# A change to a kernel

A Trainium2 kernel in Tile. Each change is traced through the code before it is run; then its result is given, and at the end why.

## The inputs

From the reference program:

~~~python
kernel_name = 'mk_conv_attn_hybrid_d2_conv_nchw384_2a8d00'
~~~

The reference program's inputs, by name, type and shape:

~~~text
x: float32 [8, 384, 32, 32]
L0_conv_qkv_w: float32 [384, 1152]
L0_conv_qkv_b: float32 [1152]
L0_conv_proj_w: float32 [384, 384]
L0_conv_proj_b: float32 [384]
L0_conv_mlp_w1: float32 [2, 192]
L0_conv_mlp_b1: float32 [192]
L0_conv_mlp_w2: float32 [192, 8]
L0_conv_mlp_b2: float32 [8]
L1_attn_qkv_w: float32 [1152, 384]
L1_attn_proj_w: float32 [384, 384]
L1_attn_proj_b: float32 [384]
L1_ffn_W1: float32 [1536, 384]
L1_ffn_b1: float32 [1536]
L1_ffn_W2: float32 [384, 1536]
L1_ffn_b2: float32 [384]
~~~

## The kernel

This version passes the check below. Parts that the changes do not touch are left out, as marked.

~~~python
from contextlib import ExitStack
import concourse.bass as bass
import concourse.tile as tile
from concourse import bass_isa, mybir
from concourse._compat import with_exitstack
from concourse.bass import ts
from concourse.masks import make_identity
F32 = mybir.dt.float32
F32R = mybir.dt.float32r
AF = mybir.ActivationFunctionType
ALU = mybir.AluOpType
AX = mybir.AxisListType
PSUM = bass.MemoryType.PSUM
DRAM = bass.MemoryType.DRAM
P = 128
QP = P // 2
B, C, IH, IW = 8, 384, 32, 32
N = IH * IW
KC = C // P
MT = N // P
HALF = 512
NH = N // HALF
H0, D0 = 8, 48
S0 = 64
# ... lines 25 to 43 left out
CUT = 4096.0
MASK = -4096
INT = mybir.dt.int32
class _Later:
    def __init__(self):
        self.due = []
    def after(self, steps, work):
        self.due.append([steps, work])
    def step(self):
        for d in self.due:
            d[0] -= 1
        ready = [d for d in self.due if d[0] <= 0]
        self.due = [d for d in self.due if d[0] > 0]
        for d in ready:
            d[1]()
# ... lines 59 to 62 left out
    held = []
# ... lines 64 to 69 left out
BLOCKS = [(pair, s) for pair in range(KC) for s in range(2)]
BLOCKS1 = [(0, 1), (0, 0), (1, 1), (2, 1), (1, 0), (2, 0)]
def _masked(nc, out, of):
    nc.vector.tensor_single_scalar(out.bitcast(INT), of.bitcast(INT), MASK, op=ALU.bitwise_and)
def _mixed(nc, out, low, high):
    nc.vector.scalar_tensor_tensor(out, low, -CUT, high, ALU.mult, ALU.add)
def _cut_weights(nc, k, w, tile, there):
    parts = {}
# ... lines 78 to 82 left out
    def high():
        parts[0] = tile("ch")
        _masked(nc, parts[0], w)
        store(0)
    def low():
        parts[1] = tile("cl")
        nc.vector.tensor_sub(parts[1], w, parts[0])
    def mixed():
        parts[2] = tile("cd")
        _mixed(nc, parts[2], parts[1], parts[0])
        store(2)
# ... lines 94 to 97 left out
class _Cut:
# ... lines 99 to 101 left out
        self.slots = [
            t[:, at : at + size] for t in tiles for at in range(0, t.shape[1] - size + 1, size)
        ]
    def load(self, n):
        pair, s = self.blocks[n]
        self.nc.sync.dma_start(
            self.slots[n % len(self.slots)].bitcast(F32),
            self.there[s * KC + pair].rearrange("p i k c -> p (i k c)"),
        )
    def products(self, n, i, out, part):
        w = self.slots[n % len(self.slots)].rearrange("p (i k c) -> p i k c", i=3, k=KC)
        for k in range(KC):
            for h in range(NH):
                self.nc.tensor.matmul(
                    out[:, h], w[:, i, k], part[k][:, ts(h, HALF)],
                    start=(k == 0 and i != 1), stop=(k == KC - 1 and i != 0),
                )
class _Shared:
    def __init__(self, tc, ctx):
        nc = tc.nc
        self.pool = ctx.enter_context(tc.tile_pool(name="s_pool", bufs=1))
        self.ps = ctx.enter_context(tc.tile_pool(name="s_ps", bufs=4, space=PSUM))
# ... lines 124 to 127 left out
    def mm2(self, name):
        return self.ps.tile([P, NH, HALF], F32, tag="p", name=name)
# ... lines 130 to 133 left out
class _Weights:
    def __init__(self, tc, ins, ready, there, shared):
        self.nc, self.ins, self.ready, self.shared = tc.nc, ins, ready, shared
        self.there = there
    def load(self, here, mean):
        self.w = here.rearrange("p (k c) -> p k c", k=KC)
        self.mean = mean
        self.nc.scalar.dma_start(
            self.w, self.ins["L1_attn_qkv_wT"].rearrange("(k p) c -> p k c", p=P)
        )
    def add(self):
        for k in range(1, KC):
            self.nc.gpsimd.tensor_add(self.mean, self.w[:, 0] if k == 1 else self.mean, self.w[:, k])
    def means(self):
        self.sums = []
        for at in range(0, 3 * C, 2 * HALF):
            pm = self.shared.mm2(f"cm{at}")
            n = min(2 * HALF, 3 * C - at)
            for h in range(-(-n // HALF)):
                w = min(HALF, n - h * HALF)
                cols = slice(at + h * HALF, at + h * HALF + w)
                self.nc.tensor.matmul(
                    pm[:, h, :w], self.shared.ones, self.mean[:, cols], start=True, stop=True
                )
            self.sums.append((at, n, pm.rearrange("p h q -> p (h q)")))
    def take(self):
        for at, n, pm in self.sums:
            self.nc.vector.tensor_scalar_mul(self.mean[:, at : at + n], pm[:, :n], 1.0 / C)
    def subtract(self, k):
        self.nc.gpsimd.tensor_sub(self.w[:, k], self.w[:, k], self.mean)
    def heads(self, k):
        nc = self.nc
        w = self.w[:, k, 0 : 2 * C].rearrange("p (h d) -> p h d", d=D1)
        hm = self.shared.pool.tile([P, 2 * H1], F32, tag="hm", name=f"hm{k}")
        nc.vector.tensor_reduce(hm, w, AX.X, ALU.add)
        nc.gpsimd.tensor_scalar(hm, hm, 1.0 / D1, 1.0, ALU.mult, ALU.mult)
# ... lines 170 to 173 left out
        at = k * 3 * C
# ... lines 175 to 177 left out
class _Start:
    def __init__(self, tc, ready, x1, shared):
        self.nc, self.ready, self.x1, self.shared = tc.nc, ready, x1, shared
    def load_weights(self):
        w = self.shared.weights("wqkv")
        self.nc.sync.dma_start(w, self.ready)
        self.wqkv = w.rearrange("p (k c) -> p k c", k=KC)
    def load_image(self):
        self.image = self.shared.image("bx0")
        self.nc.sync.dma_start(self.image, self.x1[0].rearrange("(k p) n -> p k n", p=P))
def _layer0(tc, ins, x1, sums, shared, weights, beside):
# ... lines 189 to 191 left out
    kept = keep.enter_context(tc.tile_pool(name="a_kept", bufs=1, side="right"))
    with ExitStack() as ctx:
        const = ctx.enter_context(tc.tile_pool(name="a_const", bufs=1))
        qkp = ctx.enter_context(tc.tile_pool(name="a_qk", bufs=NP0))
        ep = ctx.enter_context(tc.tile_pool(name="a_e", bufs=9))
        small = ctx.enter_context(tc.tile_pool(name="a_small", bufs=2))
        dram = keep.enter_context(tc.tile_pool(name="a_dram", bufs=2, space=DRAM))
        mm2 = shared.mm2
        rsqrt = shared.rsqrt
        def etile(name, shape=(P, N), dtype=F32):
            return ep.tile(list(shape), dtype, tag="e", name=name)
        def flat2(t):
            return t.rearrange("p h q -> p (h q)")
        later = _Later()
        over = kept.tile([P, 1], F32, tag="over", name="over")
        nc.gpsimd.memset(over, -1.0)
        SP = S0 - D0
        v = const.tile([P, MT, H0, S0], F32, tag="v", name="v")
# ... lines 210 to 214 left out
        rel = etile("rel")
        w1 = const.tile([P, HID], F32, tag="w1", name="w1")
        b1 = const.tile([HC, 2], F32, tag="b1", name="b1")
        w2 = const.tile([HC, 2, QT], F32, tag="w2", name="w2")
        b2 = const.tile([P, 1], F32, tag="b2", name="b2")
# ... lines 220 to 234 left out
        table = dram.tile([H0, NREL], F32, tag="table", name="table", bufs=1)
        def load(b):
            t = shared.image(f"xn{b}")
            for k in range(KC):
                nc.sync.dma_start(t[:, k], x[b, ts(k, P)].rearrange("p h w -> p (h w)"))
            return t
        first = load(0)
        grow = const.tile([P, H0, GW, IW], F32, tag="grow", name="grow")
        assert FR == S0 - D0
        whole = shared.weights("w0")
        plain, spare = whole[:, 0 : KC * 2 * C], whole[:, KC * 2 * C : KC * 2 * C + 2 * C]
        wqk = plain.rearrange("p (k s h d) -> p k s h d", k=KC, s=2, d=S0)
        wv = const.tile([P, KC, C], F32, tag="wv", name="wv")
        bq = const.tile([P, NF0], F32, tag="bq", name="bq")
        bqk = const.tile([P, 2, NF0], F32, tag="bqk", name="bqk")
        bv = const.tile([P, C], F32, tag="bv", name="bv")
# ... lines 251 to 264 left out
        def place_weights_qk():
            whole = 2 * NF0 * D0
            for s in range(2):
                nc.vector.tensor_copy(
                    wqk[:, :, s, :, 0:D0],
                    raw[:, :, s, 0:whole].rearrange("p k (h d) -> p k h d", d=D0),
                )
                for j in range(2):
                    at = whole + j * D0
                    nc.vector.tensor_copy(
                        wqk[:, :, s, j::2, D0:S0],
                        raw[:, :, s, at : at + D0].rearrange("p k (c d) -> p k c d", d=FR),
                    )
        def load_bias_qk():
            with nc.allow_non_contiguous_dma(reason="a bias, once"):
                for j in range(2):
                    for row, n, at, step in (
                        (j * S0, D0, j * D0, 2 * D0),
                        (j * S0 + D0, FR, (2 * NF0 + j) * D0, FR),
                    ):
                        for s in range(2):
                            nc.sync.dma_start(
                                bqk[row : row + n, s],
                                bass.AP(
                                    qkv_b.tensor, qkv_b.offset + s * C + at, [[1, n], [step, NF0]]
                                ),
                            )
        def load_weights_v_out():
            nc.sync.dma_start(wv, qkv_w[:, 2 * C : 3 * C].rearrange("(k p) c -> p k c", p=P))
            nc.sync.dma_start(bv, qkv_b[2 * C : 3 * C].partition_broadcast(P))
            pw = ins["L0_conv_proj_w"]
            for j in range(2):
                last = (2 * NF0 + j) * D0
                for row, n, at, step in (
                    (j * S0 + SP, D0, j * D0, 2 * D0),
                    (j * S0, FR, last, FR),
                ):
                    nc.sync.dma_start(
                        wp[row : row + n],
                        bass.AP(
                            pw.tensor, pw.offset + at * C, [[C, n], [step * C, NF0], [1, C]]
                        ),
                    )
                nc.sync.dma_start(wl[j * S0 + SP : (j + 1) * S0], pw[last : last + D0])
# ... lines 309 to 312 left out
        def hidden(r):
            hids = {}
            for k in range(2):
                for a in range(2):
                    ph = mm2(f"ph{r}{k}{a}")
# ... lines 318 to 323 left out
                    hid = etile(f"hid{r}{k}{a}", (HC, 2, HALF))
# ... lines 325 to 330 left out
        tiny = const.tile([P, 2], F32, tag="tiny", name="tiny")
        nc.gpsimd.memset(tiny, 0.0)
        def table_part(r, hids):
            pb = mm2(f"pb{r}")
# ... lines 335 to 340 left out
            part = etile(f"part{r}", (P, HALF))
            nc.vector.tensor_scalar_add(backwards(part[:, HALF - 1 : HALF], HALF), pb[:, 0], b2)
            for g in range(P // QT):
                at = g * QN + r * HALF
                n = min(HALF, NREL - at)
                nc.sync.dma_start(
                    table[:, NREL - at - n : NREL - at],
                    part[g * QT : g * QT + H0, HALF - n : HALF],
                )
        def grow_load(h, c, staged):
            run = (WR - 1) * RW + IW
            wide = oT[:, staged, 0 : WR * RW] if staged else etile(f"wide{h}_{c}", (P, WR * RW))
# ... lines 353 to 359 left out
        def grow_turn(h, c, wide):
            last = (WR - 1) * RW + IW - 1
            turned = backwards(wide[:, last : last + 1], (RW, WR), IW)
            if c % 2 == 0:
                nc.scalar.copy(grow[:, h, ts(c, WR), :], turned)
            else:
                nc.vector.tensor_copy(grow[:, h, ts(c, WR), :], turned)
        def group_norm(b, xn):
            stats = small.tile([P, KC, NH, 6], F32, tag="gst", name=f"gst{b}")
            there = dram.tile([C, NH * 6], F32, tag="there", name=f"there{b}")
            back = dram.tile([C, 2], F32, tag="back", name=f"back{b}")
# ... lines 371 to 374 left out
            def measure(k):
                for h in range(NH):
                    nc.vector.bn_stats(stats[:, k, h, :], xn[:, k, ts(h, HALF)])
# ... lines 378 to 387 left out
            def scatter():
                nc.vector.bn_aggr(mv, gs)
                nc.gpsimd.tensor_scalar(mv[:, 1:2], mv[:, 1:2], 1e-5, 0.0, ALU.add, ALU.add)
                nc.gpsimd.tensor_tensor(mv[:, 1:2], mv[:, 1:2], rsqrt[:GROUPS], ALU.pow)
                nc.gpsimd.tensor_scalar(
                    mv[:, 0:1], mv[:, 0:1], mv[:, 1:2], -1.0, ALU.mult, ALU.mult
# ... lines 394 to 401 left out
            def apply(k):
                if b == 0:
                    nc.vector.tensor_scalar(
                        xn[:, k, :], xn[:, k, :], sc[:, k, 1:2], sc[:, k, 0:1], ALU.mult, ALU.add
                    )
                elif b > 1:
                    nc.gpsimd.tensor_scalar(
                        xn[:, k, :], xn[:, k, :], sc[:, k, 1:2], sc[:, k, 0:1], ALU.mult, ALU.add
                    )
                else:
                    nc.scalar.activation(
                        xn[:, k, :], xn[:, k, :], AF.Identity, scale=sc[:, k, 1:2],
# ... lines 414 to 419 left out
        def project_qk(b, xn):
            qk = {
                pair: qkp.tile([P, 2, N], F32, tag="qk", name=f"qk{b}_{pair}") for pair in range(NP0)
            }
            for pair in range(NF0):
                t = qk[pair]
                for s in range(2):
                    pq = mm2(f"pq{b}_{pair}_{s}")
                    for k in range(KC):
                        for h in range(NH):
                            nc.tensor.matmul(
                                pq[:, h],
                                wqk[:, k, s, 2 * pair : 2 * pair + 2, :].rearrange(
                                    "p h d -> p (h d)"
                                ),
                                xn[:, k, ts(h, HALF)],
                                start=(k == 0), stop=(k == KC - 1),
                            )
                    bias = bqk[:, s, pair : pair + 1]
                    if s == 0:
                        nc.vector.tensor_scalar(
                            t[:, s], flat2(pq), bias, D0**-0.5, ALU.add, ALU.mult
                        )
                    else:
                        nc.scalar.activation(t[:, s], flat2(pq), AF.Identity, bias=bias)
                    later.step()
                for j in range(2):
                    nc.sync.dma_start(
                        qk[NF0][j * S0 + pair * FR : j * S0 + (pair + 1) * FR],
                        t[j * S0 + D0 : (j + 1) * S0],
                    )
# ... lines 451 to 462 stand in the diff
                return self.qk[pair]
            def high(self, k):
# ... lines 465 to 476 stand in the diff
                self.parts[1].append(t)
            def mixed(self, k):
# ... lines 479 to 491 stand in the diff
                    bias=bq[:, pair : pair + 1] if s == 0 else bqk[:, s, pair : pair + 1],
                )
                nc.vector.scalar_tensor_tensor(
                    t, flat2(ps[0]), by * (1.0 + 1.0 / CUT), t, ALU.mult, ALU.add
                )
                last = self.tile(NF0)
                for j in range(2):
                    nc.sync.dma_start(
                        last[j * S0 + pair * FR : j * S0 + (pair + 1) * FR, s],
# ... lines 501 to 508 stand in the diff
                        nc.tensor.matmul(
                            pv[:, i, 0:C], xn[:, k, ts(2 * m2 + i, P)], wv[:, k, :],
                            start=(k == 0), stop=(k == KC - 1),
                        )
                for i in range(2):
                    nc.vector.tensor_add(
                        v[:, 2 * m2 + i, :, SP:S0],
                        pv[:, i, 0:C].rearrange("p (h d) -> p h d", d=D0),
                        bv.rearrange("p (h d) -> p h d", d=D0),
                    )
                later.step()
        acc = {}
        def scores(b, qk, u, weigh):
            pair, h, m2 = u
            s = [mm2(f"s{b}_{pair}_{h}_{m2}_{j}") for j in range(2)]
            for i in range(2):
                for c in range(2):
                    for j in range(2):
                        rows = slice(j * S0, j * S0 + D0)
                        nc.tensor.matmul(
                            s[j][ts(c, QP), i], qk[pair][rows, 1, ts(4 * m2 + 2 * i + c, QP)],
                            qk[pair][rows, 0, ts(h, HALF)], start=True, stop=True,
                        )
            finish = weigh()
            w0 = GW - IH - QROWS * 2 * m2 + h * IH // NH
            es = []
            for j in range(2):
                e = etile(f"e{b}_{pair}_{h}_{m2}_{j}")
                near = grow[:, 2 * pair + j, w0, 0:1]
                nc.vector.tensor_add(
# ... lines 539 to 542 left out
                es.append(e)
# ... lines 544 to 546 left out
        def weigh(b, u, es):
            pair, h, m2 = u
            if m2 == 0:
                acc[b, pair] = mm2(f"o{b}_{pair}_{h}")
            po = acc[b, pair]
            for i in range(2):
                for r in range(2):
                    keys = ts(r, QP)
                    for j in range(2):
                        nc.tensor.matmul(
                            po[ts(j, S0), r], v[keys, 2 * m2 + i, 2 * pair + j, :],
                            es[j][keys, ts(i, HALF)], start=(m2 == 0 and i == 0),
                            stop=(m2 == MT // 2 - 1 and i == 1),
                        )
            if m2 < MT // 2 - 1:
                return None
            o = oT[:, pair, ts(h, HALF)]
            nc.scalar.copy(o, po[:, 0])
# ... lines 565 to 569 left out
        def divide(b, pair):
            o = oT[:, pair]
            sd = dram.tile([2, N], F32, tag="sd", name=f"sd{b}_{pair}")
            rd = dram.tile([2, N], F32, tag="rd", name=f"rd{b}_{pair}")
            mine = sums[:, b, pair]
            inv = kept.tile([P, 2 * N // P], F32, tag="inv", name=f"inv{b}_{pair}", bufs=2)
            for j in range(2):
                nc.sync.dma_start(sd[j : j + 1], oT[j * S0 : j * S0 + 1, pair])
# ... lines 578 to 583 left out
            later.after(2, keep_inverse)
            rb = []
            def spread():
                rb.append(kept.tile([P, N], F32, tag="rb", name=f"rb{b}_{pair}"))
                for j in range(2):
                    nc.sync.dma_start(rb[0][ts(j, S0)], rd[j].partition_broadcast(S0))
                later.after(2, multiply)
            def multiply():
                nc.gpsimd.tensor_mul(o, o, rb[0])
                if b == B - 1:
                    if pair < NF0:
                        for j in range(2):
                            nc.gpsimd.memset(oT[j * S0 : j * S0 + SP, pair], 0.0)
                elif pair == NF0:
                    for c in range(NF0):
                        for j in range(2):
                            row = j * S0 + SP + c * FR
                            nc.sync.dma_start(
                                oT[j * S0 : j * S0 + SP, c], oT[row : row + FR, pair]
                            )
            later.after(2 if pair == NF0 else 3, spread)
        pps = {}
        def products(b, m, pairs):
            if (b, m) not in pps:
                pps[b, m] = mm2(f"pp{b}_{m}")
            for k in pairs:
                for h in range(NH):
                    nc.tensor.matmul(
                        pps[b, m][:, h], (wp[:, k] if k < NF0 else wl)[:, ts(m, P)],
                        oT[:, k, ts(h, HALF)],
                        start=(k == 0), stop=(k == (NF0 if b == B - 1 else NF0 - 1)),
                    )
        def residuals(b, temp):
            res = []
            for m in range(KC):
                res.append(temp(f"res{b}_{m}"))
                nc.sync.dma_start(res[m], x[b, ts(m, P)].rearrange("p h w -> p (h w)"))
            return res
        def project_out(b, res, pairs):
            for m in range(KC):
                products(b, m, pairs)
                nc.vector.scalar_tensor_tensor(
                    res[m], flat2(pps[b, m]), bp[:, m : m + 1], res[m], ALU.add, ALU.add
                )
                nc.sync.dma_start(x1[b][ts(m, P), :], res[m])
        units = [
            (pair, h, m2) for pair in range(NP0) for h in range(NH) for m2 in range(MT // 2)
        ]
        stages = group_norm(0, first)
# ... lines 633 to 642 left out
        later.after(1, lambda: table_part(1, hids[1]))
        nc.scalar.activation(tiny[:, 1:2], tiny[:, 0:1], AF.Exp)
        weights.load(*early)
        for at, work in (
            (2, weights.add), (4, weights.means), (5, weights.take), *(
                (at + k, lambda k=k, work=work: work(k))
                for at, work in ((5, weights.subtract), (7, weights.heads)) for k in range(KC)
            ), (10, weights.store),
        ):
            later.after(at, work)
        parts = [(h, c) for h in range(H0) for c in range(4)]
        waiting = []
        def grow_loads(n, staged=None):
            for _ in range(n):
                part = parts.pop(0)
                waiting.append((*part, grow_load(*part, staged)))
        def grow_turns(n):
            for _ in range(n):
                grow_turn(*waiting.pop(0))
        for i, n in enumerate((3, 3, 3, 2, 2, 1, 1, 1)):
            later.after(i + 4, lambda n=n: grow_turns(n))
            later.after(i + 2, lambda n=n: grow_loads(n))
        for i in range(len(parts) // 2):
            later.after(i + (13 if i < 9 else 12), lambda: grow_turns(1))
            at = 1 + i % NF0 if i < 12 else 2 + i % 2
            later.after(i + 10, lambda at=at: grow_loads(1, at))
        qk = project_qk(0, first)
        project_v(0, first)
        nc.gpsimd.tensor_scalar(bq, bqk[:, 0], D0**-0.5, 1.0, ALU.mult, ALU.mult)
        for k in range(KC):
            stages = _cut_weights(
                nc, k, plain[:, ts(k, 2 * C)],
                lambda name, k=k: (
                    spare if name == "ch" else plain[:, ts(k, 2 * C)] if name == "cl"
                    else cut_tile(f"{name}0{k}")
                ),
                cut,
# ... lines 680 to 685 stand in the diff
                done = held.pop(0) if len(held) == LAG else None
                held.append(
                    (u, scores(b, qk, u, lambda: weigh(b, *done) if done else None))
                )
                if i == (12 if b == 0 else 1) and b + 1 < B:
                    xn = load(b + 1)
                    for at, stage in zip(
                        (5, 6, 7, 10, 13, *((14, 15) if b == 0 else (13, 13))),
                        group_norm(b + 1, xn),
                    ):
                        later.after(at, stage)
                if i == 3 and b > 0:
                    project_out(b - 1, residuals(b - 1, etile), range(NF0))
                if b == B - 1:
                    for at, work in beside:
                        if at == i:
                            work()
                later.step()
                if i == 28 and b == 0:
                    cuts = _Cut(
                        nc, cut, BLOCKS,
                        shared.pool.tile([P, KC * 3 * C], F32R, tag="w", name="wc"),
                    )
                    for n in range(BB):
                        cuts.load(n)
                if b in (1, 2, 3) and i == 12:
                    t = cut_tile(f"cw{b}")
                    weights.load_part(b - 1, t)
                    for at, stage in enumerate(
                        weights.cut(
                            b - 1, t, lambda name, b=b, t=t: t if name == "cl" else cut_tile(f"{name}1{b}")
# ... lines 717 to 726 stand in the diff
                    finish()
            if b + 1 == B:
                while held:
# ... lines 730 to 754 stand in the diff
        later.finish()
    def load_rest(temp):
        rest.extend(residuals(B - 1, temp))
    def finish():
        project_out(B - 1, rest, range(NF0, NP0))
        keep.close()
    rest = []
    return load_rest, finish
def _range_check(tc, sums, flag, temp):
    nc = tc.nc
    every = sums.rearrange("p b n c -> p (b n c)")
    good, bad = [], []
    def over():
        good.append(temp("good"))
        nc.vector.tensor_scalar(good[0], every, 1e-20, None, ALU.is_ge)
    def under():
        nc.vector.tensor_scalar(every, every, 1e30, None, ALU.is_le)
    def worst():
        nc.vector.tensor_scalar(good[0], good[0], -1.0, 1.0, ALU.mult, ALU.add)
        bad.extend((temp("bad"), temp("worst")))
        nc.vector.tensor_reduce(bad[0][:, 0:1], good[0], AX.X, ALU.max)
        nc.gpsimd.partition_all_reduce(
            bad[1][:, 0:1], bad[0][:, 0:1], P, bass_isa.ReduceOp.max
        )
    return [
        over, under, lambda: nc.vector.tensor_mul(good[0], good[0], every), worst,
        lambda: nc.vector.tensor_copy(flag, bad[1][:, 0:1]),
    ]
def _layer0_shifted(tc, ins, x1):
    nc = tc.nc
    x = ins["x"]
    with ExitStack() as ctx:
        const = ctx.enter_context(tc.tile_pool(name="g_const", bufs=1))
        ident = const.tile([P, P], F32, tag="ident", name="ident")
        make_identity(nc, ident)
        gn_eps = const.tile([P, 1], F32, tag="gn_eps", name="gn_eps")
        nc.vector.memset(gn_eps, 1e-5)
        gmat = const.tile([P, KC, C], F32, tag="gmat", name="gmat")
        nc.sync.dma_start(gmat, ins["gmat"].rearrange("(k p) c -> p k c", p=P))
        wqk = const.tile([P, KC, 2, H0, S0], F32, tag="wqk", name="wqk")
        wv = const.tile([P, KC, C], F32, tag="wv", name="wv")
        bqk = const.tile([P, 2, NP0], F32, tag="bqk", name="bqk")
        bv = const.tile([P, C], F32, tag="bv", name="bv")
        wp = const.tile([P, NP0, C], F32, tag="wp", name="wp")
        bp = const.tile([P, KC], F32, tag="bp", name="bp")
# ... lines 800 to 803 left out
        for k in range(KC):
            for s in range(2):
                nc.sync.dma_start(
                    wqk[:, k, s, :, 0:D0],
                    qkv_w[ts(k, P), ts(s, C)].rearrange("p (h d) -> p h d", d=D0),
                )
        nc.sync.dma_start(wv, qkv_w[:, 2 * C : 3 * C].rearrange("(k p) c -> p k c", p=P))
        nc.sync.dma_start(bv, qkv_b[2 * C : 3 * C].partition_broadcast(P))
        for h in range(H0):
            rows = slice((h % 2) * S0, (h % 2) * S0 + D0)
            for s in range(2):
                at = s * C + h * D0
                nc.sync.dma_start(bqk[rows, s, h // 2 : h // 2 + 1], qkv_b[at : at + D0].unsqueeze(1))
            nc.sync.dma_start(wp[rows, h // 2, :], ins["L0_conv_proj_w"][ts(h, D0), :])
        with nc.allow_non_contiguous_dma(reason="a bias, once"):
            nc.sync.dma_start(bp, ins["L0_conv_proj_b"].rearrange("(k p) -> p k", p=P))
        grow = const.tile([P, H0, GW, IW], F32, tag="grow", name="grow")
        _relative_bias(tc, ins, grow)
        xp = ctx.enter_context(tc.tile_pool(name="g_x", bufs=1))
        one = ctx.enter_context(tc.tile_pool(name="g_one", bufs=1))
        two = ctx.enter_context(tc.tile_pool(name="g_two", bufs=2))
        sp = ctx.enter_context(tc.tile_pool(name="g_s", bufs=4))
        small = ctx.enter_context(tc.tile_pool(name="g_small", bufs=4))
        ps_s = ctx.enter_context(tc.tile_pool(name="g_ps_s", bufs=2, space=PSUM))
        ps_t = ctx.enter_context(tc.tile_pool(name="g_ps_t", bufs=2, space=PSUM))
        ps_m = ctx.enter_context(tc.tile_pool(name="g_ps_m", bufs=2, space=PSUM))
        v = one.tile([P, MT, H0, S0], F32, tag="v", name="v")
# ... lines 831 to 833 left out
        def load(b):
            t = xp.tile([P, KC, N], F32, tag="x", name="x")
            nc.sync.dma_start(t, x[bass.ds(b, 1)].rearrange("o (k p) h w -> p (o k) (h w)", p=P))
            return t
        def group_norm(b, xt, xn):
# ... lines 839 to 844 left out
            pm = mm(f"gm")
            for m in range(KC):
                for k in range(KC):
                    nc.tensor.matmul(
                        pm[:, m : m + 1], gmat[:, k, ts(m, P)], mv[:, k, 0:1],
# ... lines 850 to 852 left out
            nc.vector.tensor_copy(gmean, pm[:, 0:KC])
# ... lines 854 to 867 left out
            for k in range(KC):
                nc.vector.tensor_scalar(
                    xn[:, k, :], xt[:, k, :], gmean[:, k : k + 1], rstd[:, k : k + 1],
                    ALU.subtract, ALU.mult,
                )
        def project_v(b, xn):
            for mt in range(MT):
                pv = mm(f"pv{mt}")
                for k in range(KC):
                    nc.tensor.matmul(
                        pv[:, 0:C], xn[:, k, ts(mt, P)], wv[:, k, :],
                        start=(k == 0), stop=(k == KC - 1),
                    )
                nc.vector.tensor_add(
                    v[:, mt, :, 0:D0],
                    pv[:, 0:C].rearrange("p (h d) -> p h d", d=D0),
                    bv.rearrange("p (h d) -> p h d", d=D0),
                )
        def project_qk(b, pair, xn):
            qk = two.tile([P, 2, N], F32, tag="qk", name=f"qk{pair}")
            for s in range(2):
                for h in range(NH):
                    pq = mm(f"pq{pair}_{s}_{h}")
                    for k in range(KC):
                        nc.tensor.matmul(
                            pq,
                            wqk[:, k, s, 2 * pair : 2 * pair + 2, :].rearrange("p h d -> p (h d)"),
                            xn[:, k, ts(h, HALF)],
# ... lines 896 to 898 left out
                    if s == 0:
                        nc.vector.tensor_scalar(
                            qk[:, s, ts(h, HALF)], pq, bias, D0**-0.5, ALU.add, ALU.mult
# ... lines 902 to 905 left out
        def batch(b, xt):
            xn = one.tile([P, KC, N], F32, tag="xn", name=f"xn")
            group_norm(b, xt, xn)
            project_v(b, xn)
            oT = one.tile([P, NP0, N], F32, tag="oT", name=f"oT")
            qks, pts = {}, {}
            def scores(u):
                pair, q2, j, i = u
                if pair not in qks:
                    qks[pair] = project_qk(b, pair, xn)
# ... lines 916 to 918 left out
                rows = slice(j * S0, j * S0 + D0)
# ... lines 920 to 928 left out
                nc.vector.tensor_tensor_reduce(
                    out=e, in0=s, in1=grow[:, h, w0 : w0 + IH, :].rearrange("p w c -> p (w c)"),
                    scale=1.0, scalar=-3.4e38, op0=ALU.add, op1=ALU.max, accum_out=mx,
# ... lines 932 to 938 left out
                nc.gpsimd.tensor_scalar(e, e, rden, 1.0, ALU.mult, ALU.mult)
                return e
            def weigh(u, e):
                pair, q2, j, i = u
                h = 2 * pair + j
                if i == 0:
                    pts[pair, q2, j] = two.tile(
                        [P, MT, 2, P], F32, tag="pt", name=f"pt{h}_{q2}"
                    )
                pt = pts[pair, q2, j]
                for g in range(2):
# ... lines 950 to 952 left out
                    if g == 0:
                        nc.scalar.copy(pt[:, 0:4, i, :], tp)
# ... lines 955 to 958 left out
                rows = slice(j * S0, (j + 1) * S0)
                po = mm(f"po{h}_{q2}")
                for m in range(MT):
                    nc.tensor.matmul(
                        po[rows, 0 : 2 * P], v[:, m, h, :], pt[:, m].rearrange("p i q -> p (i q)"),
                        start=(m == 0), stop=(m == MT - 1),
                    )
                nc.scalar.copy(oT[rows, pair, ts(q2, 2 * P)], po[rows, 0 : 2 * P])
            units = [
                (pair, q2, j, i)
                for pair in range(NP0) for q2 in range(MT // 2) for j in range(2) for i in range(2)
            ]
            _pipeline(units, scores, weigh)
            for h in range(NH):
                for m in range(KC):
# ... lines 974 to 980 left out
                    nc.vector.scalar_tensor_tensor(xs, pp, bp[:, m : m + 1], xs, ALU.add, ALU.add)
            nc.sync.dma_start(x1[bass.ds(b, 1)].rearrange("o (k p) n -> p (o k) n", p=P), xt)
        with tc.For_i(0, B, 1) as b:
            batch(b, load(b))
def _relative_bias(tc, ins, grow):
    nc = tc.nc
    with ExitStack() as ctx:
        once = ctx.enter_context(tc.tile_pool(name="r_once", bufs=1))
        pool = ctx.enter_context(tc.tile_pool(name="r_pool", bufs=2))
        psum = ctx.enter_context(tc.tile_pool(name="r_psum", bufs=2, space=PSUM))
        dram = ctx.enter_context(tc.tile_pool(name="r_dram", bufs=1, space=DRAM))
# ... lines 992 to 1003 left out
        for at in range(0, NREL, HALF):
# ... lines 1005 to 1018 left out
        flat = dram.tile([H0, NREL], F32, tag="flat", name="flat")
# ... lines 1020 to 1033 left out
def _layer1(tc, ins, x1, out, shared, start, there, before=None, check=None):
    nc = tc.nc
    with ExitStack() as ctx:
        def pool(name, bufs):
            return ctx.enter_context(tc.tile_pool(name=name, bufs=bufs, reuse_waits="tile"))
        const = pool("b_const", 1)
# ... lines 1040 to 1043 left out
        dram = ctx.enter_context(tc.tile_pool(name="b_dram", bufs=2, space=DRAM))
        later = _Later()
        mm2 = shared.mm2
        rsqrt, ones = shared.rsqrt, shared.ones
        def wtile(name, shape=(P, N), dtype=F32):
            return work.tile(list(shape), dtype, tag="w", name=name)
        def flat2(t):
            return t.rearrange("p h q -> p (h q)")
        def load(b):
            if b % 2 == 0:
                t = shared.image(f"bx{b}")
            else:
                t = xp.tile([P, KC, N], F32, tag="x", name=f"bx{b}")
            nc.sync.dma_start(t, x1[b].rearrange("(k p) n -> p k n", p=P))
            return t
        def chunked(name, cols):
            t = const.tile([P, ins[name].shape[0] // P, cols], F32, tag=name, name=name)
            nc.sync.dma_start(t, ins[name].rearrange("(k p) c -> p k c", p=P))
            return t
        def per_partition(name):
            n = ins[name].shape[0] // P
            t = const.tile([P, n], F32, tag=name, name=name)
# ... lines 1066 to 1070 left out
        wqkv, first = start.wqkv, start.image
# ... lines 1072 to 1099 left out
        wv = const.tile([P, KC, C], F32, tag="wv", name="wv")
# ... lines 1101 to 1103 left out
        more_cut = const.tile([P, 3 * KC * P], F32R, tag="wx", name="wx")
# ... lines 1105 to 1110 left out
        def fold(name, xt):
            xs, sqs, one = [], [], []
            def first():
                sqs.append(square(name, xt, 0))
                xs.append(wtile("tx" + name))
                nc.vector.tensor_add(xs[0], xt[:, 0], xt[:, 1])
# ... lines 1117 to 1138 left out
            d = dram.tile([4, HALF], F32, tag="ts", name="td" + name)
# ... lines 1140 to 1154 left out
        def project_qk(b, pair, s, xt, dst, sq, step=True, middle=None):
            pq = mm2(f"pq{b}_{pair}_{s}")
            order = [(k, h) for k in range(KC) for h in range(NH)]
# ... lines 1158 to 1164 left out
            def take():
                t = qkp.tile([P, N], F32, tag="qk", name=f"qk{b}_{pair}_{s}")
                if s == 0:
                    nc.vector.tensor_copy(t, flat2(pq))
                else:
                    nc.vector.tensor_copy(
                        t.rearrange("c (m p) -> c p m", m=MT),
                        flat2(pq).rearrange("c (p m) -> c p m", m=MT),
                    )
                dst[pair, s] = t
                q = wtile(f"qsq{b}_{pair}_{s}")
                nc.scalar.activation(q, flat2(pq), AF.Square)
                sq[pair, s] = q
# ... lines 1178 to 1207 left out
        def project_cut(b, n, parts, dst, sq, step=True, middle=None, order=(2, 0, 1)):
            pair, s = BLOCKS1[n]
            name = f"{b}_{pair}_{s}"
            ps = mm2("pg" + name), mm2("pm" + name)
# ... lines 1212 to 1217 left out
            def take():
                t = qkp.tile([P, N], F32, tag="qk", name="qk" + name)
                to = t if s == 0 else t.rearrange("c (m p) -> c p m", m=MT)
                of = flat2(ps[0])
                if s == 1:
                    of = of.rearrange("c (p m) -> c p m", m=MT)
                with_ = q if s == 0 else q.rearrange("c (p m) -> c p m", m=MT)
                nc.vector.scalar_tensor_tensor(to, of, 1.0 + 1.0 / CUT, with_, ALU.mult, ALU.add)
                dst[pair, s] = t
                nc.scalar.activation(with_, to, AF.Square)
                sq[pair, s] = q
# ... lines 1229 to 1274 left out
        def project_v(b, xt, m2, c=None, copy=nc.vector.tensor_copy):
            pv = mm2(f"pv{b}_{m2}")
            for i in range(2):
                for k in range(KC):
                    nc.tensor.matmul(
                        pv[:, i, 0:C],
                        xt[:, k].rearrange("c (p m) -> c m p", m=MT)[:, 2 * m2 + i],
                        wv[:, k], start=(k == 0), stop=(k == KC - 1),
                    )
            if c is None:
                copy(v[:, 2 * m2 : 2 * m2 + 2], pv[:, :, 0:C])
            else:
                for i in range(2):
                    m = 2 * m2 + i
                    nc.vector.tensor_scalar_mul(v[:, m], pv[:, i, 0:C], c[:, 1, m : m + 1])
            later.step()
# ... lines 1291 to 1293 left out
        def sign_weights(name, weights, chunks, size):
# ... lines 1295 to 1297 left out
            def load():
                for g in range(NG):
                    raw.append(wtile(f"raw{name}{g}", (P, chunks, size)))
                    nc.sync.dma_start(
                        raw[g], ins[name].rearrange("(k p) c -> p k c", p=P)[:, :, ts(g, size)]
                    )
            def total(g):
                nc.vector.tensor_reduce(mine[:, g : g + 1], raw[g], AX.XY, ALU.add)
            def means():
                pm = mm2(f"gm{name}")
# ... lines 1308 to 1318 left out
        def scores(b, qk, kc, u, weigh):
            pair, h, m2 = u
# ... lines 1321 to 1361 left out
        def weigh(b, oT, u, es):
            pair, h, m2 = u
# ... lines 1364 to 1469 left out
        def layer_norm(b, xt, c):
            high = wide.tile([P, KC, N], F32R, tag="o", name=f"un{b}")
# ... lines 1472 to 1520 left out
        def feed_forward_1(b, un, between):
            y1, py = [], {}
            parts = small.tile([P, FC], F32, tag="parts1", name=f"parts1_{b}")
            def products(m, k):
                if k == 0:
                    py[m] = mm2(f"y1p{b}_{m}")
                for i in range(2):
                    for h in range(NH):
                        nc.tensor.matmul(
                            py[m][:, h], w1[:, k, ts(m, P)], un[k][i][:, ts(h, HALF)],
                            start=(k == 0 and i == 0), stop=(k == KC - 1 and i == 1),
                        )
# ... lines 1533 to 1545 left out
        class Supply:
# ... lines 1547 to 1552 left out
            def split(self, k):
# ... lines 1554 to 1556 left out
                high = work.tile([P, N], F32R, tag="w", name=f"hy{self.b}_{k}")
# ... lines 1558 to 1563 left out
        def feed_forward_2(b, supply, between, xt):
            py = [mm2(f"y2p{b}_{m}") for m in range(KC)]
            def products(k, m):
                for i in range(2):
                    for h in range(NH):
                        nc.tensor.matmul(
                            py[m][:, h], w2[:, k, ts(m, P)], supply.parts[k][i][:, ts(h, HALF)],
                            start=(k == 0 and i == 0), stop=(k == FC - 1 and i == 1),
                        )
# ... lines 1573 to 1589 left out
            def add(k):
# ... lines 1591 to 1599 left out
        def head_rows(b):
            return dram.tile([NP1, 8, HALF], F32, tag="hs", name=f"hd{b}")
# ... lines 1602 to 1640 left out
        for name, weights, shape, at, totals, means, signs in (
            ("L1_ffn_W1T", lambda: w1, (KC, FF // NG), 2, (5, 5, 5, 6, 6), 8, (9, 9, 9, 10, 10)),
            ("L1_ffn_W2T", lambda: w2, (FC, C // NG), 7, (10, 11, 12, 13, 14), 16, (17, 18, 19, 22, 23)),
        ):
# ... lines 1645 to 1654 left out
        for b in range(B):
# ... lines 1656 to 1662 left out
            for i, u in enumerate(units):
# ... lines 1664 to 1670 left out
                if i == 3:
# ... lines 1672 to 1675 left out
                    ahead = load(b + 1) if more else None
# ... lines 1677 to 1680 left out
                    if more and b > 0:
                        if cuts is None:
                            cuts = _Cut(
                                nc, there, BLOCKS1,
                                shared.pool.tile([P, KC * 3 * C], F32R, tag="w", name="wc1"),
# ... lines 1686 to 1716 left out
            else:
                nqk, sq, d, nkc = {}, {}, head_rows(b + 1), kc_tile(b + 1)
                def project(n, step=True, middle=None, order=(2, 0, 1)):
                    if b == 0:
                        return project_qk(b + 1, *BLOCKS[n], ahead, nqk, sq, step, middle)
                    return project_cut(b + 1, n, parts, nqk, sq, step, middle, order)
# ... lines 1723 to 1757 left out
                if b == 0:
                    project(1)
                    take = project(2, step=False)
# ... lines 1761 to 1764 left out
                    take = project(3, step=False)
# ... lines 1766 to 1823 left out
def tile_conv_attn_hybrid(ctx: ExitStack, tc: tile.TileContext, ins, out):
    dram = ctx.enter_context(tc.tile_pool(name="x1", bufs=1, space=DRAM))
# ... lines 1826 to 1831 left out
    with ExitStack() as main, tc.manual_schedule():
        shared = _Shared(tc, main)
        start = _Start(tc, ready, x1, shared)
        before = _layer0(
            tc, ins, x1, sums, shared, _Weights(tc, ins, ready, there, shared),
            [(5, start.load_weights), (6, start.load_image)],
        )
# ... lines 1839 to 1843 left out
    with tc.If(out_of_range > 0):
        _layer0_shifted(tc, ins, x1)
        with ExitStack() as again, tc.manual_schedule():
            shared = _Shared(tc, again)
# ... lines 1848 to 1884 left out
~~~

## The check

Each version is built for the chip and then run in the instruction-level simulator with its race detector on. The run must end, and the outputs must be finite and agree with the reference within bounds. A version can fail by a data race, a semaphore race, a deadlock, NaN or inf, wrong values, a read of memory that it has not written, or a refusal by the build. The simulator fills memory that was never written with NaN and refuses most reads of bytes that still belong to an earlier tile. Tile gives a tile its slot at its first write; tiles of one tag take their slots in the order in which the code first writes them, while other ready work may be reordered; a deadlock over slots is found when the kernel is built.

## Change 1, to the kernel above

~~~diff
--- before.py
+++ after.py
@@ -451,12 +451,29 @@
             return qk
         BB = len(BLOCKS) // 2
         cut = dram.tile([len(BLOCKS), P, 3, KC, P], F32, tag="cut", name="cut", bufs=1)
+        cut_v = dram.tile([P, 3, KC, C], F32, tag="cutv", name="cutv", bufs=1)
         def cut_tile(name):
             return etile(name)[:, 0 : 2 * C]
+        def cut_weights_v(k):
+            w = wv[:, k]
+            t = etile(f"cv{k}")
+            high, mixed = t[:, 0:C], t[:, HALF : HALF + C]
+            def first():
+                _masked(nc, high, w)
+                nc.sync.dma_start(cut_v[:, 0, k], high)
+                nc.vector.tensor_sub(w, w, high)
+            def second():
+                _mixed(nc, mixed, w, high)
+                nc.sync.dma_start(cut_v[:, 2, k], mixed)
+                nc.vector.tensor_scalar_mul(w, w, CUT)
+                nc.sync.dma_start(cut_v[:, 1, k], w)
+            first()
+            later.after(2, second)
         class Ahead:
             def __init__(self, b, xn):
                 self.b, self.xn = b, xn
                 self.qk = {}
+                self.parts, self.ps = [[], [], []], {}
             def tile(self, pair):
                 if pair not in self.qk:
                     self.qk[pair] = qkp.tile([P, 2, N], F32, tag="qk", name=f"qk{self.b}_{pair}")
@@ -465,12 +482,10 @@
                 return self.tile(k // 2)[:, k % 2]
             def mask(self, k):
                 _masked(nc, self.high(k), self.xn[:, k])
-            def highs(self):
-                self.parts = [[], [], []]
-                for k in range(KC):
-                    t = etile(f"xh{self.b}_{k}", dtype=F32R)
-                    nc.scalar.copy(t, self.high(k))
-                    self.parts[0].append(t)
+            def round(self, k):
+                t = etile(f"xh{self.b}_{k}", dtype=F32R)
+                nc.scalar.copy(t, self.high(k))
+                self.parts[0].append(t)
             def low(self, k):
                 t = etile(f"xl{self.b}_{k}", dtype=F32R)
                 nc.vector.tensor_sub(t, self.xn[:, k], self.high(k))
@@ -479,13 +494,15 @@
                 t = etile(f"xd{self.b}_{k}", dtype=F32R)
                 _mixed(nc, t, self.parts[1][k].bitcast(F32), self.high(k))
                 self.parts[2].append(t)
-            def project(self, cuts, n, order):
+            def products(self, cuts, n, i):
+                if (n, i // 2) not in self.ps:
+                    pair, s = BLOCKS[n]
+                    self.ps[n, i // 2] = mm2(f"p{'gm'[i // 2]}{self.b}_{pair}_{s}")
+                cuts.products(n, i, self.ps[n, i // 2], self.parts[i])
+            def take(self, n):
                 pair, s = BLOCKS[n]
                 t = self.tile(pair)[:, s]
-                name = f"{self.b}_{pair}_{s}"
-                ps = mm2("pg" + name), mm2("pm" + name)
-                for i in order:
-                    cuts.products(n, i, ps[i // 2], self.parts[i])
+                ps = self.ps.pop((n, 0)), self.ps.pop((n, 1))
                 by = D0**-0.5 if s == 0 else 1.0
                 nc.scalar.activation(
                     t, flat2(ps[1]), AF.Identity, scale=-by / CUT,
@@ -501,8 +518,37 @@
                         t[j * S0 + D0 : (j + 1) * S0],
                     )
                 later.step()
-        def project_v(b, xn, some=range(MT // 2)):
-            for m2 in some:
+            def load_weights_v(self, wh):
+                t = shared.pool.tile([P, KC, N], F32R, tag="x", name=f"wx{self.b}")
+                t = t.rearrange("p k n -> p (k n)")[:, 0 : 2 * KC * C]
+                nc.sync.dma_start(
+                    t.bitcast(F32), cut_v[:, 1:3].rearrange("p i k c -> p (i k c)")
+                )
+                t = t.rearrange("p (i k c) -> p i k c", i=2, k=KC)
+                self.wv = wh, t[:, 0], t[:, 1]
+            def project_v(self, m2):
+                ps = [mm2(f"v{g}{self.b}_{m2}") for g in "gm"]
+                for i in range(2):
+                    for part in (2, 0, 1):
+                        for k in range(KC):
+                            nc.tensor.matmul(
+                                ps[part // 2][:, i, 0:C],
+                                self.parts[part][k][:, ts(2 * m2 + i, P)], self.wv[part][:, k],
+                                start=(k == 0 and part != 1), stop=(k == KC - 1 and part != 0),
+                            )
+                for i in range(2):
+                    to = v[:, 2 * m2 + i, :, SP:S0]
+                    pg, pm = (p[:, i, 0:C].rearrange("p (h d) -> p h d", d=D0) for p in ps)
+                    nc.vector.scalar_tensor_tensor(
+                        to, pm, -1.0 / CUT, bv.rearrange("p (h d) -> p h d", d=D0),
+                        ALU.mult, ALU.add,
+                    )
+                    nc.vector.scalar_tensor_tensor(
+                        to, pg, 1.0 + 1.0 / CUT, to, ALU.mult, ALU.add
+                    )
+                later.step()
+        def project_v(b, xn):
+            for m2 in range(MT // 2):
                 pv = mm2(f"pv{b}_{m2}")
                 for i in range(2):
                     for k in range(KC):
@@ -680,6 +726,8 @@
             )
             for at, stage in zip(((9, 11, 13, 15), (20, 21, 22, 23), (24, 25, 26, 27))[k], stages):
                 later.after(at + 1, stage)
+        for k in range(KC):
+            later.after(17 + k, lambda k=k: cut_weights_v(k))
         for b in range(B):
             held = []
             for i, u in enumerate(units):
@@ -717,10 +765,14 @@
                         )
                     ):
                         later.after(4 + at, stage)
-                if b + 1 < B and i in (28, 29, 31):
-                    if i == 28:
+                masks, rounds = ((28, 29, 31), ()) if b == 0 else ((25, 26, 27), (28, 29, 30))
+                if b + 1 < B:
+                    if i == masks[0]:
                         ahead = Ahead(b + 1, xn)
-                    ahead.mask((28, 29, 31).index(i))
+                    if i in masks:
+                        ahead.mask(masks.index(i))
+                    if i in rounds:
+                        ahead.round(rounds.index(i))
             def weigh_held():
                 finish = weigh(b, *held.pop(0))
                 if finish is not None:
@@ -730,25 +782,37 @@
                     weigh_held()
                 break
             order = [n % len(BLOCKS) for n in range(b % 2 * BB, b % 2 * BB + len(BLOCKS))]
-            def project(some):
-                for n in some:
-                    ahead.project(cuts, n, (0, 1, 2) if n == order[0] else (2, 0, 1))
-                    if n in order[:BB]:
-                        cuts.load((n + BB) % len(BLOCKS))
-            ahead.highs()
+            if b == 0:
+                wh = const.tile([P, KC, C], F32R, tag="wv", name="wvh")
+                nc.sync.dma_start(wh.bitcast(F32), cut_v[:, 0])
+                for k in range(KC):
+                    ahead.round(k)
             for k in range(2):
                 ahead.low(k)
-            project_v(b + 1, xn, [0])
             weigh_held()
             ahead.low(2)
+            ahead.load_weights_v(wh)
             weigh_held()
-            ahead.mixed(0)
-            project_v(b + 1, xn, [1])
-            for k in range(1, KC):
+            for k in range(KC):
                 ahead.mixed(k)
-            project(order[:BB])
-            project_v(b + 1, xn, [2, 3])
-            project(order[BB:])
+            def load_behind(n):
+                if n in order[:BB]:
+                    cuts.load((n + BB) % len(BLOCKS))
+            for n in order[:2]:
+                for i in range(2):
+                    ahead.products(cuts, n, i)
+            for n in order[:2]:
+                ahead.products(cuts, n, 2)
+                ahead.take(n)
+                load_behind(n)
+            for at, n in enumerate(order[2:], 2):
+                for i in (2, 0, 1):
+                    ahead.products(cuts, n, i)
+                ahead.take(n)
+                load_behind(n)
+                if at == BB - 1:
+                    for m2 in range(MT // 2):
+                        ahead.project_v(m2)
             qk = ahead.qk
         for m in range(KC):
             products(B - 1, m, range(NF0))
~~~

### Trace

1. The diff, hunk by hunk.
 - Hunk 1 adds the DRAM tile `cut_v` [P,3,KC,C] and `cut_weights_v(k)`, which takes one "e" slot and rewrites `wv[:, k]` in place. It also sets `self.parts`/`self.ps` at construction.
 - Hunk 2 replaces `highs` by `round(k)`.
 - Hunk 3 splits `project` into `products` (PSUM tag "p") and `take`.
 - Hunk 4 adds `load_weights_v` (`shared.pool`, tag "x", 12 KiB per partition) and an F32R `project_v`; the old one now covers all four `m2`.
 - Hunk 5 schedules the V cuts at steps 17, 18, 19.
 - Hunk 6 moves masks to units 25–27 and rounds to 28–30 for b > 0.
 - Hunk 7 adds `wh` (const, tag "wv") and reorders the batch boundary.

2. Is the arithmetic right? Write x = h+l and w = H+L. `first` stores H and leaves L in `w`. `second` forms H−4096·L before `tensor_scalar_mul(w, w, CUT)`, then stores 4096·L as part 1. The activation parts are h, l and h−4096·l.
 - pg = hH + 4096·lL.
 - pm = hH − 4096(hL+lH) + 4096²·lL.
 - pg(1+1/4096) − pm/4096 = hH + hL + lH + lL(4096+1−4096), which is the full product.
 - The code applies −1/CUT to pm with the bias, then 1+1/CUT to pg. The mask clears twelve bits, so each part is short and should survive F32R.

3. Who writes `cut_v` before it is read? Steps after `project_v(0, first)` come one per unit, so k=0,1,2 run `first` in units 16, 17, 18 and `second` in units 18, 19, 20. Planes 0, 2 and 1 of every k are therefore issued by unit 20. The reads of `cut_v[:, 0]` and `cut_v[:, 1:3]` come after unit 31, on a pool tile whose accesses are tracked. No byte is missing.

4. Can `wh` take the slot of `wv`? Both are 3·384·4 = 4608 bytes, tag "wv". The users of `wv` are `project_v(0, first)` and the cuts, all issued by unit 20. The old `project_v` is no longer called for later batches, so nothing asks for `wv` after `wh` is written. `wh` is loaded once, at b == 0, and kept. The in-place cut follows the matmuls of batch 0 that read it, and Tile orders that write behind the reads.

5. Do the nine "e" slots suffice? `weigh_held()` twice per boundary, with `held` reset for the next batch, implies LAG = 2. Each unit writes two tiles after its `weigh`, so four remain held. In units 16–20 at most three cv tiles are live: 4+3 = 7. The `cd` tile for k=1 belongs to steps 21–24, when cv2 is finishing; one more still fits.

6. Boundary for b = 0: held 4 + three rounds + two lows = 9. `weigh_held` frees 2, `low(2)` gives 8, the next frees 2 (6), and three mixed give 9. For b = 1: in unit 28, 4+1; unit 30, 4+3 = 7; unit 31 stays 7 because its `weigh` frees two first. Two lows make 9, then the same sequence follows. The count never passes nine.

7. Would a strict rotation of slots break this? e28×2, r0, e29×2, r1, e30×2, r2, e31×2, low0 would put low0 on r0's slot while r0 is live. The passing code has `t = cut_tile(f"cw{b}")` at unit 12, with its cut stages starting at unit 15. The eight score tiles of units 13–16 and the `ch` tile come before the stage at unit 16 that should still need `t` as the low part; the printed `low` reads `w`. Rotation would already stop there, and the scheduler is described as allotting from free slots. The suspicion does not hold.

8. PSUM: four "p" tiles of two banks. The first two blocks open g0 and g1, then m0; `take` releases g0 and m0; then m1. That is three live, then three. Later blocks hold two, as does `project_v`. The accumulators of the last pair finish in the second `weigh_held`, ahead of all products.

9. Flags: i=0 starts at k=0 without stop, i=1 continues and stops, i=2 starts and stops alone. In `project_v` the order 2,0,1 gives the same per `i`. `ps[...][:, i, 0:C]` is 384 fp32 inside bank i, so the start of i=1 clears another bank; the Trainium skill's PSUM page limits the clear to the written bank and quadrants. Each vector instruction has one PSUM input (pm with `bv`, then pg with `to`), as that page requires.

10. Tag "x": `image` is left out, so its tag and count are unseen. If it is the same single slot, `wx` waits for the last reader of `xn`. The masks and `low(0..2)` precede `load_weights_v`; `mixed` reads parts[1] and the qk tile; the new `project_v` reads only parts. Nothing reads `xn` afterwards. The next image load at unit 1 waits for `wx`, last read at the boundary. If the tag were a different one, 12 KiB would be added to a total that cannot be formed.

11. The earlier masks write `tile(0)` and `tile(1)` in units 25–27. Four qk slots hold batch b; pairs 0 and 1 finish their scores in units 7 and 15. For b > 0, xn's normalization is scheduled for unit 13 (load at 1, stage 13), ahead of unit 25. For b = 0, delay 15 from unit 12 fires in unit 26, ahead of 28. Rounds at 28–30 follow their masks.

12. Does `take` overwrite a mask still needed? The highs in `tile(0)`/`tile(1)` are read by `round`, `low` and `mixed`, all before the first `take`. `load_behind` refills slot n%3 after block n's products, and each of order[3:] is loaded that way before its use. Steps per boundary remain 6+4 = 10. V is rewritten after both held weighs, and columns 0:SP are untouched.

13. Operand shapes: `t` flattened is 3072 wide and the slice 2304 = 2·3·384, matching `cut_v[:, 1:3]`. F32R destinations are loaded through `bitcast(F32)`, as in `_Cut.load`. Both matmul operands are F32R.

14. No fault emerges. The riskiest new access is `wx` taking the image's slot, closed by `ahead.low(2)` standing before `ahead.load_weights_v(wh)`; next is the exact fit of nine "e" tiles. The remaining doubt is the unseen `image` definition. The version should pass.

Verdict before the run: it passes the check (chance of passing: 86 in 100).

### Result

The version passed the check. It also gave the right result on a Trainium2 chip.

## Why change 1 passed

A near version deadlocked:

~~~text
DeadlockException: Deadlock detected!
Tile wvh_1441 (needed by I-1442, InstDMACopy from kernel.py::787) is waiting for a slot of tag 'wv' of pool 'a_const' (bufs=1); all of that tag's slots are held by wv_127.
Tile xd1_2_1486 (needed by I-1487, InstTensorScalarPtr from kernel.py::75) is waiting for a slot of tag 'e' of pool 'a_e' (bufs=9); all of that tag's slots are held by cv1_1431, xd1_0_1482, xd1_1_1484, xh1_0_1443, xh1_1_1445, xh1_2_1447, xl1_0_1449, xl1_1_1451, xl1_2_1461.
If the tiles on a line above must be live at the same time, raise bufs= for their tag or give some of them another tag.
  line 1945, in kernel: with _tile.TileContext(nc) as tc:
~~~

From that version to this one:

~~~diff
--- before.py
+++ after.py
@@ -728,5 +728,5 @@
                 later.after(at + 1, stage)
         for k in range(KC):
-            later.after(30 + 2 * k, lambda k=k: cut_weights_v(k))
+            later.after(17 + k, lambda k=k: cut_weights_v(k))
         for b in range(B):
             held = []
~~~

The fragile place is where work delayed through `later` meets the batch boundary. `wh` takes the only slot of tag 'wv', and the boundary fills all nine 'e' slots. `later.after(17 + k, ...)` keeps both clear: the firsts run in units 16, 17, 18 and the seconds in units 18, 19, 20, so the last use of `wv` and of every cv tile is issued before `wh` and the roundings.

With `30 + 2 * k`, cut 0 ran in units 29 and 31. Cut 1 began in unit 31, and its `second` was due at step 34, as was cut 2's `first`. After unit 31 the next `later.step()` calls stand in `take`, behind the `wh` load and all of `mixed`. So `wv_127` still had accesses to come when `wvh_1441` needed its slot. `cv1_1431` with three xh, three xl and two xd tiles made nine when `xd1_2_1486` asked.

The deciding rule, from the task's slot rule and the message: a tile whose remaining accesses cannot be issued until another tile's first write has been cannot give that tile its slot. Being written later in the code is not enough by itself. The four held score tiles, `cv1_1431`, three xh tiles and `xl1_0_1449` fill the nine slots, yet the message shows `xl1_1_1451` holding one. So ready matmuls of the held weighs, written behind `low(1)`, must have run ahead of it. The build stopped there, so nothing of the near version reached a chip.

The trace in hindsight. Steps 3 and 4 decided it: all users of `wv` are issued by unit 20, ahead of `wh`. Steps 5 and 6 add the count, and 4+3+2 = 9, 7, 8, 6, 9 recounts correctly; the near message shows the same full pool, with cv1 in place of the ninth tile.

Step 7 is false in "its cut stages starting at unit 15": the block stands behind that unit's `later.step()`, so delay 4 from unit 12 fires in unit 16. Its rotation argument also leans on left-out stages.

Step 8 is false in "then three": once the first `take` has released g0 and m0, only g1 and then m1 are live, which is two. The peak of three, within four tiles, stands.

Step 5 inferred LAG from `weigh_held()`, and step 10 guessed the tag of `image`; both definitions are left out. The pass settles that the slots and space suffice, and the chip run gave the right result.

To carry over. When delayed work shares a one-slot tag or a full pool with a batch boundary, count the step at which its last access is issued and check that it precedes the next tile's first write, remembering that steps inside the boundary may come only after that write.
